# A change to a kernel

A Trainium2 kernel in Tile. Each change is traced through the code before it is run; then its result is given, and at the end why.

## The inputs

The reference program's inputs, by name, type and shape:

~~~text
L0_attn_x: float32 [8, 512, 512]
L0_attn_lora_start_indices: int32 [4]
L0_attn_Wq: float32 [512, 512]
L0_attn_Aq: float32 [4, 16, 512]
L0_attn_Bq: float32 [4, 512, 16]
L0_attn_Wk: float32 [512, 512]
L0_attn_Ak: float32 [4, 16, 512]
L0_attn_Bk: float32 [4, 512, 16]
L0_attn_Wv: float32 [512, 512]
L0_attn_Av: float32 [4, 16, 512]
L0_attn_Bv: float32 [4, 512, 16]
L0_attn_Wo: float32 [512, 512]
L0_attn_Ao: float32 [4, 16, 512]
L0_attn_Bo: float32 [4, 512, 16]
L0_ffn_ln1_w: float32 [512]
L0_ffn_ln2_w: float32 [512]
L0_ffn_Wq: float32 [512, 512]
L0_ffn_Wk: float32 [512, 512]
L0_ffn_Wv: float32 [512, 512]
L0_ffn_Wo: float32 [512, 512]
L0_ffn_A: float32 [512, 16]
L0_ffn_B: float32 [16, 2048]
L0_ffn_W_in_base: float32 [2048, 512]
L0_ffn_W_up_base: float32 [2048, 512]
L0_ffn_W_down: float32 [512, 2048]
~~~

## The kernel

This version passes the check below.

~~~python
from contextlib import ExitStack
import numpy as np
import concourse.bass as bass
import concourse.tile as tile
from concourse import mybir
from concourse.masks import make_identity
F32 = mybir.dt.float32
FPR = mybir.dt.float32r
F16 = mybir.dt.float16
BF = mybir.dt.bfloat16
I32 = mybir.dt.int32
AF = mybir.ActivationFunctionType
ALU = mybir.AluOpType
AX = mybir.AxisListType
ENG = mybir.EngineType
S, D, H, HD, FF, R, NA = 512, 512, 16, 32, 2048, 16, 4
SCALE = 1.0 / float(np.sqrt(np.float32(HD)))
PSHIFT = 10.0 * float(np.log(2.0)) * float(np.sqrt(HD)) / 2.0**14
NEG = -1.0e30
MUNIT = 2.0**14
PREP, DELAY = 2.0, 12.0
WE, MIDX, SLOT = 2.0, 3, 2
WX, WY, WO, WP, WL = 0.3, 1.1, 0.5, 1.0, 2.0
def attn_factory(tc, a, out, NB):
    nc = tc.nc
    V, A, P, T = nc.vector, nc.scalar, nc.gpsimd, nc.tensor
    def f(x):
        return x.bitcast(F32)
    def r(x):
        return x.bitcast(FPR)
    sb = tc.alloc_tile_pool(name="sb", bufs=1)
    ps = tc.alloc_tile_pool(name="ps", bufs=1, space=bass.MemoryType.PSUM)
    dr = tc.alloc_tile_pool(name="dr", bufs=1, space=bass.MemoryType.DRAM)
    cnt = [0]
    def nm(t):
        cnt[0] += 1
        return f"{t}_{cnt[0]}"
    def st(shape, dt, tag, bufs=1):
        return sb.tile(shape, dt, tag=tag, name=nm(tag), bufs=bufs)
    spare = {"on": True, "n": 0}
    def pt(shape, tag="s", bufs=4):
        if tag == "s" and spare["on"]:
            spare["n"] += 1
            tag, bufs = (("s", 4), ("acc0", 1), ("s", 4), ("acc1", 1), ("s", 4), ("gu", 1), ("s", 4))[spare["n"] % 7]
        return ps.tile(shape, F32, tag=tag, name=nm("p" + tag), bufs=bufs)
    def dt_(shape, dt, tag, bufs=1):
        return dr.tile(shape, dt, tag=tag, name=nm("d" + tag), bufs=bufs)
    load = nc.sync.dma_start
    state = {"pe": None}
    def PE(ins):
        state["pe"] = ins.ins
        return ins
    ident = st([128, 128], F32, "ident")
    make_identity(nc, ident)
    identb = st([128, 128], BF, "identb")
    V.tensor_copy(identb, ident)
    mq = st([128, 128], BF, "mq")
    P.memset(mq, 0.0)
    P.affine_select(out=mq, in_=mq, compare_op=ALU.is_ge, fill=NEG, base=0,
                    pattern=[[-1, 128]], channel_multiplier=1)
    mk = st([128, 128], BF, "mk")
    P.memset(mk, 0.0)
    P.affine_select(out=mk, in_=mk, compare_op=ALU.is_ge, fill=NEG, base=0,
                    pattern=[[1, 128]], channel_multiplier=-1)
    ones = st([128, 128], F32, "ones")
    V.memset(ones, 1.0)
    onesb = st([128, 128], BF, "onesb")
    V.memset(onesb, 1.0)
    identh = st([128, 128], F16, "identh")
    V.tensor_copy(identh, ident)
    nb = st([128, 18], F32, "nb")
    load(out=nb, in_=a["nb"])
    cos = st([128, 512], F32, "cos")
    load(out=cos, in_=a["cos"])
    sin = st([128, 512], F32, "sin")
    load(out=sin, in_=a["sin"])
    ln1 = st([128, 4], F32, "ln1")
    load(out=ln1, in_=a["ln1"])
    ln2 = st([128, 4], F32, "ln2")
    load(out=ln2, in_=a["ln2"])
    sc = st([128, 16], F32, "sc")
    NS = 4
    qst = [st([98, 2, 512], F16, f"qst{i}") for i in range(NS)]
    kst = [st([98, 2, 512], F16, f"kst{i}") for i in range(NS)]
    for i in range(NS):
        P.memset(kst[i][96:98], MUNIT)
    bmx = [st([128, 2, 4, 4], F32, f"bmx{i}") for i in range(2)]
    for i in range(2):
        P.memset(bmx[i], -3.0e38)
    vv = st([128, 4, 16, 66], F16, "vv")
    P.memset(vv[:, :, :, 32:33], 1.0)
    def small(shape=(128, 1), dt=F32, tag="sm"):
        n = int(np.prod(shape[1:]))
        return st(list(shape), dt, f"{tag}{n}", 6)
    def rsqrt(x, n):
        i = small((128, n), I32)
        V.tensor_single_scalar(i, x.bitcast(I32), 1, op=ALU.logical_shift_right)
        y = small((128, n), I32)
        V.tensor_scalar(y, i, -1.0, 1597463007.0, ALU.mult, ALU.add)
        y = y.bitcast(F32)
        for _ in range(3):
            t = small((128, n))
            V.scalar_tensor_tensor(t, y, -0.5, y, ALU.mult, ALU.mult)
            t2 = small((128, n))
            V.tensor_tensor(t2, t, x, ALU.mult)
            y2 = small((128, n))
            V.scalar_tensor_tensor(y2, t2, 1.5, y, ALU.add, ALU.mult)
            y = y2
        return y
    def pow2(x, dst, inv):
        V.tensor_single_scalar(dst.bitcast(I32), x.bitcast(I32), 0x7F800000, op=ALU.bitwise_and)
        V.tensor_scalar(inv.bitcast(I32), dst.bitcast(I32), -1.0, 2130706432.0, ALU.mult, ALU.add)
    def psum_all(cols, n):
        p = pt([128, 512])
        T.matmul(p[:, :n], ones, cols, start=True, stop=True)
        o = small((128, 1))
        V.tensor_reduce(o, p[:, :n], AX.X, ALU.add)
        return o
    def pmax_all(col):
        p = pt([128, 512])
        T.transpose(p[0:1, 0:128], col, ident)
        m = small((128, 1))
        V.tensor_reduce(m[0:1], p[0:1, 0:128], AX.X, ALU.max)
        p2 = pt([128, 512])
        T.matmul(p2[:, 0:1], ones[0:1, :], m[0:1], start=True, stop=True)
        o = small((128, 1))
        V.tensor_copy(o, p2[:, 0:1])
        return o
    def sqmax(x):
        t = small((128, 4))
        V.tensor_tensor(t, x, x, ALU.mult)
        m = small((128, 1))
        V.tensor_reduce(m, t, AX.X, ALU.max)
        return pmax_all(m)
    def rownorms(raw, lnw, m):
        p = pt([128, 512])
        for k in range(4):
            q = st([128, 512], BF, "sqb", 2)[:, 0:256]
            A.activation(q, raw[:, k], AF.Square, scale=1.0 if lnw is None else lnw[:, k : k + 1])
            T.matmul(p[:, 0:256], onesb, q, start=k == 0, stop=k == 3)
        V.tensor_reduce(m, p[:, 0:256], AX.X, ALU.max)
    def mm3(p, wh, wl, xh, xl, first, last):
        T.matmul(p, wh, xh, start=first, stop=False)
        T.matmul(p, wh, xl, start=False, stop=False)
        PE(T.matmul(p, wl, xh, start=False, stop=last))
    s_w1 = dt_([4, 2, 128, 2, 4, 256], F32, "w1")
    s_w2 = dt_([3, 2, 128, 2, 4, 256], F16, "w2")
    s_iu = dt_([16, 128, 2, 2, 4, 128], F16, "iu")
    s_wd = dt_([16, 128, 2, 512], F32, "wd")
    s_la = dt_([NA * 128, 512], F32, "la")
    s_lb = dt_([513, 512], F32, "lb")
    s_xn = [dt_([4, 128, 512], F32, f"xn{i}") for i in range(2)]
    sti = small((128, 4), I32)
    load(out=sti, in_=a["starts"])
    stf = small((128, 4))
    V.tensor_copy(stf, sti)
    bi = st([128, 8, 4], I32, "bi")
    P.iota(bi, pattern=[[1, 8], [0, 4]], base=0, channel_multiplier=0)
    bf = st([128, 8, 4], F32, "bf")
    V.tensor_copy(bf, bi)
    cmp_ = st([128, 8, 4], F32, "cmp")
    V.tensor_tensor(cmp_, bf, stf.unsqueeze(1).to_broadcast([128, 8, 4]), ALU.is_ge)
    cn = st([128, 8], F32, "cn")
    V.tensor_reduce(cn, cmp_, AX.X, ALU.add)
    V.tensor_scalar(cn, cn, -1.0, 0.0, ALU.add, ALU.max)
    V.tensor_scalar(cn, cn, float(NA - 1), None, ALU.min)
    pi = small((128, 1), I32)
    P.iota(pi, pattern=[[0, 1]], base=0, channel_multiplier=1)
    pf = small((128, 1))
    V.tensor_copy(pf, pi)
    ia = st([128, 8], F32, "ia")
    V.tensor_scalar(ia, cn, 128.0, pf, ALU.mult, ALU.add)
    idxa = st([128, 8], I32, "idxa")
    V.tensor_copy(idxa, ia)
    ib = st([128, 5, 8], F32, "ib")
    for j in range(5):
        V.tensor_scalar(ib[:, j], cn, nb[:, 13 + j : 14 + j], nb[:, 8 + j : 9 + j], ALU.mult, ALU.add)
    idxb = st([128, 5, 8], I32, "idxb")
    V.tensor_copy(idxb, ib)
    def gather(dst, src, col):
        P.indirect_dma_start(out=dst, out_offset=None, in_=src, in_offset=bass.IndirectOffsetOnAxis(ap=col, axis=0))
    vsq = st([128, 8], F32, "vsq")
    brow = st([128, 1], F32, "brow")
    V.memset(vsq, 0.0)
    def raw_w1(i, g, tag="iu"):
        raw = st([128, 4, 256], F32, tag, 2)
        load(out=raw, in_=a["w1"][i, g])
        return raw
    def prep_w1(i, g, raw):
        if i == 2:
            w = [st([128, 4, 256], F32, "hl", 4) for _ in range(2)]
        else:
            t = st([128, 2, 4, 256], F32, "xT" if i < 2 and g == 1 else "w", 2)
            w = [t[:, 0], t[:, 1]]
        A.copy(r(w[0]), raw)
        V.tensor_tensor(r(w[1]), raw, w[0], ALU.subtract)
        if i == 2:
            junk = st([128, 1024], BF, "t", 4)
            A.activation(junk, raw.rearrange("p k c -> p (k c)"), AF.Square,
                         accum_out=vsq[:, g : g + 1])
        return w
    def keep_w1(i, g, w):
        for z in range(2):
            load(out=s_w1[i, g][:, z], in_=w[z])
    def lora_raw():
        raw = st([128, 1024], F32, "hl", 4)
        load(out=raw, in_=a["la"])
        rb = [st([128, 512], F32, "y", 4) for _ in range(2)]
        for j in range(2):
            load(out=rb[j], in_=a["lb"][:, j])
        return raw, rb
    def prep_lora(raw, rb):
        hi = st([128, 1024], F32, "hl", 4)
        A.copy(r(hi), raw)
        lo = st([128, 1024], F32, "hl", 4)
        V.tensor_tensor(r(lo), raw, hi, ALU.subtract)
        dst = s_la.rearrange("(x p) c -> p x c", x=NA)
        for z, t in ((0, hi), (1, lo)):
            load(out=dst[:, :, 256 * z : 256 * z + 256], in_=t.rearrange("p (x c) -> p x c", x=NA))
        zt = st([128, 512], F32, "t", 4)
        V.memset(zt[0:1], 0.0)
        load(out=s_lb[512:513], in_=zt[0:1])
        for j in range(2):
            hb = st([128, 512], F32, "hq", 4)
            A.copy(r(hb), rb[j])
            lb = st([128, 512], F32, "hq", 4)
            V.tensor_tensor(r(lb), rb[j], hb, ALU.subtract)
            for h in range(2):
                for z, t in ((0, hb), (1, lb)):
                    q = (2 * j + h) * 128 + z * 64
                    load(out=s_lb[q : q + 64], in_=t[64 * h : 64 * h + 64])
    def lora_norms(raw, rb):
        q = st([128, 512], BF, "sqb", 2)
        A.activation(q, rb[0], AF.Square)
        bm = small((128, 8))
        for j in range(2):
            p = pt([128, 512])
            rows = slice(64 * j, 64 * j + 64)
            T.matmul(p, onesb[rows], q[rows], start=True, stop=True)
            V.tensor_reduce(bm[:, j : j + 1], p, AX.X, ALU.max)
        V.tensor_tensor(brow, bm[:, 0:1], bm[:, 1:2], ALU.max)
        rv = raw.rearrange("p (x c) -> p x c", c=64)
        for c0, n, col in ((32, 16, 2), (0, 32, 4)):
            junk = st([128, 1024], BF, "t", 4)
            A.activation(junk[:, 0 : 16 * n].rearrange("p (x c) -> p x c", x=16), rv[:, :, c0 : c0 + n], AF.Square,
                         accum_out=vsq[:, col : col + 1])
        junk = st([128, 1024], BF, "t", 4)
        A.activation(junk[0:64, 0:512], rb[1][0:64], AF.Square, accum_out=vsq[0:64, 3:4])
    vb2 = st([128, 1], F32, "vb2")
    qb2 = st([128, 1], F32, "qb2")
    def exps(ex, s, inv):
        V.tensor_scalar(ex[:, 0:1], inv, inv, SCALE, ALU.mult, ALU.mult)
        V.tensor_scalar(ex[:, 1:2], s, s, PSHIFT, ALU.mult, ALU.mult)
    def query_bound(m):
        w2 = small()
        V.tensor_reduce(w2, m, AX.X, ALU.max)
        ab = small()
        a2 = psum_all(vsq[:, 4:5], 1)
        V.tensor_tensor(ab, a2, brow[:, 0:1], ALU.mult)
        V.tensor_tensor(qb2, ab, w2, ALU.add)
        V.tensor_scalar(qb2, qb2, 4.2, 1e-30, ALU.mult, ALU.max)
    def value_bound():
        wv2 = psum_all(vsq[:, 0:2], 2)
        av2 = psum_all(vsq[:, 2:3], 1)
        bv2 = psum_all(vsq[:, 3:4], 1)
        ab2 = small()
        V.tensor_tensor(ab2, av2, bv2, ALU.mult)
        V.tensor_tensor(vb2, ab2, wv2, ALU.add)
        V.tensor_scalar(vb2, vb2, 2.0, 1e-30, ALU.mult, ALU.max)
    wa = st([128, 2, 4, 112], FPR, "wa")
    ah = st([128, 2, 4, 112], F16, "ah")
    bst = st([112, 1024], FPR, "bst")
    nsq = st([128, 32], F32, "nsq")
    p2 = st([128, 1], F32, "p2")
    i2 = st([128, 1], F32, "i2")
    kept = []
    def keep():
        while kept:
            keep_w1(*kept.pop(0))
            yield PREP
    def prep2():
        k = 0
        for i in range(3):
            for g in range(2):
                raw = st([128, 4, 256], F32, "wd", 2)
                load(out=raw, in_=a["w2"][i, g])
                rownorms(raw, ln1, nsq[:, k : k + 1])
                k += 1
                yield PREP
        b2 = small()
        V.tensor_reduce(b2, nsq[:, 0:6], AX.X, ALU.max)
        V.tensor_scalar(b2, b2, 1.05, 1e-30, ALU.mult, ALU.max)
        pow2(rsqrt(b2, 1), p2, i2)
        V.tensor_scalar(sc[:, 0:4], ln1, p2, 2.0**14, ALU.mult, ALU.mult)
        V.tensor_scalar(sc[:, 5:6], i2, 2.0**-10, None, ALU.mult)
        s7 = small()
        V.tensor_scalar(s7, p2, 2.0**7, None, ALU.mult)
        i7 = small()
        V.tensor_scalar(i7, i2, 2.0**-7, None, ALU.mult)
        exps(sc[:, 12:14], s7, i7)
        for i in range(3):
            for g in range(2):
                raw = st([128, 4, 256], F32, "wd", 2)
                load(out=raw, in_=a["w2"][i, g])
                for kk in range(4):
                    P.tensor_scalar(raw[:, kk], raw[:, kk], sc[:, kk : kk + 1], 1.0, ALU.mult, ALU.mult)
                w = st([128, 2, 4, 256], F16, "iu", 2)
                A.copy(w[:, 0], raw)
                V.tensor_tensor(w[:, 1], raw, w[:, 0], ALU.subtract)
                load(out=s_w2[i, g], in_=w)
                yield PREP
        a112 = st([128, 4, 112], F32, "t", 4)
        load(out=a112, in_=a["a112"])
        wps = pt([128, 4, 128])
        for kk in range(4):
            raw = st([128, 4, 256], F32, "hl", 4)
            rw = raw[:, 0:2].rearrange("p a b -> p (a b)")
            load(out=rw, in_=a["wo2"][:, kk])
            for c in range(4):
                T.matmul(wps[:, c, 0:112], rw[:, c * 128 : c * 128 + 128], a112[:, kk],
                         start=(kk == 0 and c == 0), stop=(kk == 3 and c == 3), skip_group_check=True)
        A.copy(wa[:, 0], wps[:, :, 0:112])
        V.tensor_tensor(wa[:, 1], wps[:, :, 0:112], f(wa[:, 0]), ALU.subtract)
        yield PREP
    def prep3():
        l2m = sqmax(ln2)
        a112 = st([128, 4, 112], F32, "t", 4)
        load(out=a112, in_=a["a112"])
        k = 0
        for q in range(16):
            raw = st([128, 4, 256], F32, "hl", 4)
            rf = raw.rearrange("p a b -> p (a b)")
            load(out=rf, in_=a["wiu"][q])
            junk = st([128, 1024], BF, "t", 4)
            A.activation(junk, rf, AF.Square, accum_out=nsq[:, k : k + 1])
            k += 1
            yield PREP
        junk = st([128, 1024], BF, "t", 4)
        A.activation(junk[:, 0:448], a112.rearrange("p a b -> p (a b)"), AF.Square, accum_out=nsq[:, k : k + 1])
        f2 = psum_all(nsq[:, 0:17], 17)
        b2 = small()
        V.tensor_scalar(b2, f2, l2m, 1e-30, ALU.mult, ALU.max)
        pow2(rsqrt(b2, 1), p2, i2)
        V.tensor_scalar(sc[:, 6:10], ln2, p2, 2.0**14, ALU.mult, ALU.mult)
        V.tensor_scalar(sc[:, 10:11], i2, 2.0**-25, None, ALU.mult)
        V.tensor_scalar(sc[:, 11:12], i2, i2, 2.0**-49, ALU.mult, ALU.mult)
        for kk in range(4):
            P.tensor_scalar(a112[:, kk], a112[:, kk], sc[:, 6 + kk : 7 + kk], 1.0, ALU.mult, ALU.mult)
        A.copy(ah[:, 0], a112)
        V.tensor_tensor(ah[:, 1], a112, ah[:, 0], ALU.subtract)
        raw = st([128, 4, 256], F32, "hl", 4)
        rb = raw.rearrange("p a b -> p (a b)")[0:112]
        load(out=rb, in_=a["bst"])
        o = st([128, 2, 512], F32, "hl", 4)
        oh = o.rearrange("p a b -> p (a b)")[0:112]
        A.copy(r(oh), rb)
        V.scalar_tensor_tensor(bst, oh, nb[0:112, 7:8], rb, ALU.mult, ALU.add)
        yield PREP
    def chain(*gens):
        for g in gens:
            yield from g
    def load_pair(p, dq, dk):
        q, k = qst[p % NS], kst[p % NS]
        for dst, src, order in ((q, dq, (0, 1, 0)), (k, dk, (0, 0, 1))):
            for i, hl in enumerate(order):
                load(out=dst[32 * i : 32 * i + 32], in_=src[hl].rearrange("(h x) t -> x h t", x=32))
    def maxima(p, ex):
        q, k = qst[p % NS], kst[p % NS]
        bm = bmx[p % 2]
        flat = bm.rearrange("p h g s -> p (h g s)")
        for i, grp in enumerate((((0, 3, 0),), ((1, 3, 0),), ((0, 0, 0), (0, 2, 128)), ((1, 0, 0), (1, 2, 128)),
                                 ((0, 1, 0), (1, 1, 256)))):
            ss = pt([128, 512])
            for j, (h, t, off) in enumerate(grp):
                n = 128 * (t + 1)
                T.matmul(ss[:, off : off + n], q[0:96, h, t * 128 : t * 128 + 128], k[0:96, h, 0:n],
                         start=j == 0, stop=False, skip_group_check=True)
                PE(T.matmul(ss[:, off + n - 128 : off + n], identb, mq, start=False, stop=off + n == 512,
                            skip_group_check=True))
            dst = (flat[:, 12:16], flat[:, 28:32], flat[:, 3:7], flat[:, 19:23], bm[:, :, 2, 0:2])[i]
            src = ss.rearrange("p (g c) -> p g c", g=4) if i < 4 else ss.rearrange("p (h g c) -> p h g c", h=2, g=2)
            V.tensor_reduce(dst, src, AX.X, ALU.max)
            if i < 4:
                yield
        mx = st([128, 8], F32, "mx", 2)
        V.tensor_reduce(mx, bm.rearrange("p h g s -> p (h g) s"), AX.X, ALU.max)
        m = st([128, 2, 2, 2], F32, "mneg", 2)
        V.tensor_scalar(m.rearrange("p h b a -> p h a b"), mx.rearrange("p (h a b) -> p h a b", h=2, a=2),
                        -1.0 / MUNIT, ex[:, 1:2], ALU.mult, ALU.add)
        m = m.rearrange("p h b a -> p (h b a)")
        n2 = st([128, 16], F16, "mpc", 2)
        V.tensor_copy(n2[:, 0:8], m)
        V.tensor_tensor(n2[:, 8:16], m, n2[:, 0:8], ALU.subtract)
        yield
        pp = pt([128, 512])
        PE(T.matmul(pp[0:16, 0:128], n2, identh, start=True, stop=True))
        ms = st([16, 128], F16, "ms", 2)
        A.copy(ms, pp[0:16, 0:128])
        for i in range(2):
            load(out=q[96 + i : 97 + i], in_=ms[8 * i : 8 * i + 8])
        yield
    def values(p, ex, O):
        q, k = qst[p % NS], kst[p % NS]
        pv = pt([128, 512], "pv", 1)
        grps = (((0, 0, 0),), ((1, 0, 0),), ((0, 1, 0), (0, 3, 384)), ((1, 1, 0), (1, 3, 384)),
                ((0, 2, 0), (1, 2, 256)))
        first = True
        def products(gi, grp, ph, pl):
            nonlocal first
            for h, kc, off in grp:
                hh = 2 * p + h
                for t in range(kc, 4):
                    o = off + (t - kc) * 128
                    bl = 4 * h + 3 - t
                    c = 65 * bl
                    whole = 65 if bl < 7 else 33
                    T.matmul(pv[:, c : c + whole], ph[:, o : o + 128], vv[:, kc, hh, 0:whole],
                             start=first, stop=False, skip_group_check=True)
                    first = False
                    if bl == 7:
                        T.matmul(pv[:, c : c + 32], ph[:, o : o + 128], vv[:, kc, hh, 33:65],
                                 start=False, stop=False, skip_group_check=True)
                    PE(T.matmul(pv[:, c : c + 33], pl[:, o : o + 128], vv[:, kc, hh, 0:33],
                                start=False, stop=gi == 4 and h == 1 and t == 3, skip_group_check=True))
        prev = None
        for gi, grp in enumerate(grps):
            ss = pt([128, 512])
            for h, kc, off in grp:
                n = 512 - 128 * kc
                T.matmul(ss[:, off : off + n], k[0:98, h, kc * 128 : kc * 128 + 128], q[0:98, h, kc * 128 : 512],
                         start=off == 0, stop=False, skip_group_check=True)
                PE(T.matmul(ss[:, off : off + 128], identb, mk, start=False, stop=off + n == 512,
                            skip_group_check=True))
            p32 = st([128, 512], F32, "p32", 2)
            A.activation(p32, ss, AF.Exp, scale=ex[:, 0:1])
            ph = st([128, 512], F16, "ph", 4)
            A.activation(ph, ss, AF.Exp, scale=ex[:, 0:1])
            pl = st([128, 512], F16, "pl", 4)
            V.tensor_tensor(pl, p32, ph, ALU.subtract)
            yield
            if prev is not None:
                products(*prev)
            prev = (gi, grp, ph, pl)
            if gi < 4:
                yield
        products(*prev)
        rec = st([128, 8], F32, "rec", 2)
        V.reciprocal(rec, bass.AP(pv.tensor, 32, ((512, 128), (65, 8))))
        blk = pv[:, 0:455].rearrange("p (b c) -> p b c", c=65)
        o = st([128, 8, 32], F32, "o", 2)
        A.copy(o, bass.AP(pv.tensor, 0, ((512, 128), (65, 8), (1, 32))))
        V.tensor_tensor(o[:, 0:7], o[:, 0:7], blk[:, :, 33:65], ALU.add)
        c0 = 64 * (p % 2)
        V.tensor_tensor(O[:, :, c0 : c0 + 64].rearrange("p t (j d) -> p j t d", j=2),
                        o.rearrange("p (j t) d -> p j t d", j=2),
                        rec.rearrange("p (j t) -> p j t", j=2).unsqueeze(3).to_broadcast([128, 2, 4, 32]), ALU.mult)
        yield
    def out_transposed(O, dst):
        p = pt([128, 512])
        for t in range(4):
            T.transpose(p[:, t * 128 : t * 128 + 128], O[:, 3 - t, :], ident)
        A.copy(r(dst[:, 0]), p)
        V.tensor_tensor(r(dst[:, 1]), p, dst[:, 0], ALU.subtract)
    def attention(src, ex, oT, mid, late):
        for p in range(3):
            load_pair(p, *src(p))
        x = chain(maxima(0, ex), maxima(1, ex))
        for _ in mid:
            yield WP
            for _ in range(MIDX):
                if next(x, 0) is None:
                    yield WX
        for _ in x:
            yield WX
        O = None
        x = iter(())
        behind_ = []
        for p in range(8):
            if p + 3 < 8:
                if p == 1:
                    for _ in late:
                        yield WP
                load_pair(p + 3, *src(p + 3))
            if p % 2 == 0:
                O = st([128, 4, 128], F32, "O", 2)
            x1 = x
            x = maxima(p + 2, ex) if p + 2 < 8 else iter(())
            for i, _ in enumerate(values(p, ex, O)):
                if i == SLOT:
                    next(x1, None)
                    for q in behind_:
                        out_transposed(*q)
                    behind_ = []
                if p == 0 and i % 2 == 1 and next(late, 0) is None:
                    yield WP
                if i % 2 == 0:
                    yield 0.4 * WY
                    next(x, None)
                yield 0.3 * WY
            if p % 2 == 1:
                oT.append(st([128, 2, 512], F32, "act", 4))
                behind_.append((O, oT[-1]))
                yield WO
        yield WE
        for q in behind_:
            out_transposed(*q)
    def stage1(b, xT):
        lg = st([128, 8, 4, 16], F32, "xt", 3)
        gather(lg.rearrange("p s j c -> p (s j c)"), s_la, idxa[:, b : b + 1])
        la = st([128, 2, 4, 176], F32, "la")
        for j, (c0, n) in enumerate(((0, 3), (48, 3), (96, 2), (128, 3))):
            P.tensor_copy(r(la.rearrange("p z k c -> p (z k) c")[:, :, c0 : c0 + 16 * n].rearrange("p s (n c) -> p s n c", n=n)),
                          r(lg[:, :, j].unsqueeze(2).to_broadcast([128, 8, n, 16])))
        lB = []
        for j in range(4):
            t = st([128, 512], F32, "lb", 4)
            gather(t, s_lb, idxb[:, j, b : b + 1])
            lB.append(t)
        xs = []
        pn = pt([128, 512])
        for k in range(4):
            if b == 0:
                xr = xraw[k]
            else:
                xr = st([128, 512], F32, "xt", 3)
                load(out=xr, in_=a["xT"][b, k * 128 : k * 128 + 128, :])
            x2 = st([128, 2, 512], F32, "act", 4)
            A.copy(r(x2[:, 0]), xr)
            V.tensor_tensor(r(x2[:, 1]), xr, x2[:, 0], ALU.subtract)
            xs.append(x2)
            q = st([128, 512], BF, "sqb", 2)
            A.activation(q, xr, AF.Square)
            T.matmul(pn, onesb, q, start=k == 0, stop=k == 3)
        xm = st([128, 1], F32, "xm", 2)
        V.tensor_reduce(xm, pn, AX.X, ALU.max)
        if b == 0:
            wqk = st([128, 4], F32, "wqk")
            first = {}
            for i, g in raws0:
                first[i, g] = prep_w1(i, g, raws0[i, g])
            for j, raw in enumerate(raws0.values()):
                rownorms(raw, None, wqk[:, j : j + 1])
            lora_norms(*lraw)
        def scale(bound, up):
            b2 = small()
            V.tensor_tensor(b2, xm, bound, ALU.mult)
            V.tensor_scalar(b2, b2, 1e-30, None, ALU.max)
            p = small()
            i = small()
            pow2(rsqrt(b2, 1), p, i)
            o = st([128, 2], F32, "sv", 4)
            V.tensor_scalar(o[:, 0:1], p, up, None, ALU.mult)
            V.tensor_scalar(o[:, 1:2], i, 1.0 / up, None, ALU.mult)
            return o
        if b == 0:
            query_bound(wqk)
        sq = scale(qb2, 2.0**12)
        ex = st([128, 2], F32, "ex", 2)
        exps(ex, sq[:, 0:1], sq[:, 1:2])
        def weights(i, g):
            if b == 0:
                w = first[i, g] if i < 2 else prep_w1(i, g, raw_w1(i, g))
                if i < 3:
                    kept.append((i, g, w))
                else:
                    keep_w1(i, g, w)
                return w
            w = st([128, 2, 4, 256], F32, "w", 2)
            load(out=w, in_=s_w1[i, g])
            return w[:, 0], w[:, 1]
        def project(i, g, dst):
            w = weights(i, g)
            res = []
            for j in range(2):
                p = pt([128, 512])
                cs = slice(j * 128, j * 128 + 128)
                for k in range(4):
                    mm3(p, r(w[0][:, k, cs]), r(w[1][:, k, cs]), r(xs[k][:, 0]), r(xs[k][:, 1]), k == 0, False)
                T.matmul(p, r(lB[i][:, g * 256 + j * 128 : g * 256 + j * 128 + 128]), r(L), start=False, stop=True)
                res.append(p)
                if j == 0:
                    yield
            pa, pb = res
            t1 = st([128, 512], F32, "t", 4)
            t2 = st([128, 512], F32, "t", 4)
            t3 = st([128, 512], F32, "t", 4)
            t4 = st([128, 512], F32, "t", 4)
            V.tensor_tensor(t1, pa, cos, ALU.mult)
            V.tensor_tensor(t3, pa, sin, ALU.mult)
            V.tensor_tensor(t2, pb, sin, ALU.mult)
            V.tensor_tensor(t4, pb, cos, ALU.mult)
            V.tensor_tensor(t1, t1, t2, ALU.subtract)
            V.tensor_tensor(t3, t3, t4, ALU.add)
            d = dt_([2, 128, 2, 512], F16, "bq", 8)
            for o12, o in ((0, t1), (1, t3)):
                hl = st([128, 2, 512], F16, "hq", 4)
                A.activation(hl[:, 0], o, AF.Copy, scale=sq[:, 0:1])
                V.scalar_tensor_tensor(hl[:, 1], o, sq[:, 0:1], hl[:, 0], ALU.mult, ALU.subtract)
                for z in range(2):
                    load(out=d[z][:, o12, :], in_=hl[:, z])
            dst[g] = d
            yield
        p = pt([128, 512])
        for k in range(4):
            mm3(p, r(la[:, 0, k, 0:128]), r(la[:, 1, k, 0:128]), r(xs[k][:, 0]), r(xs[k][:, 1]), k == 0, k == 3)
        lh = st([128, 512], F32, "t", 4)
        A.copy(r(lh), p)
        L = st([128, 512], F32, "L")
        V.scalar_tensor_tensor(r(L), lh, nb[:, 0:1], p, ALU.mult, ALU.add)
        yield WP
        dq = [None, None]
        dk = [None, None]
        for _ in chain(project(0, 0, dq), project(1, 0, dk)):
            yield 0.5 * WP
        wv = []
        for g in range(2):
            wv.append(weights(2, g))
        if b == 0:
            value_bound()
        sv = scale(vb2, 2.0**15)
        def value(t):
            p = pt([128, 512])
            ts = slice(t * 128, t * 128 + 128)
            for g in range(2):
                pg = p[:, g * 256 : g * 256 + 256]
                for k in range(4):
                    xh, xl = r(xs[k][:, 0, ts]), r(xs[k][:, 1, ts])
                    T.matmul(pg, xh, r(wv[g][0][:, k]), start=k == 0 and g == 0, stop=False, skip_group_check=True)
                    T.matmul(pg, xh, r(wv[g][1][:, k]), start=False, stop=False, skip_group_check=True)
                    T.matmul(pg, xl, r(wv[g][0][:, k]), start=False, stop=False, skip_group_check=True)
            T.matmul(p, r(L[:, ts]), r(lB[2]), start=False, stop=False, skip_group_check=True)
            PE(T.matmul(p, r(L[:, ts]), r(lB[3]), start=False, stop=True, skip_group_check=True))
            pr = p.rearrange("p (h d) -> p h d", d=32)
            A.activation(vv[:, t, :, 0:32], pr, AF.Copy, scale=sv[:, 0:1])
            V.scalar_tensor_tensor(vv[:, t, :, 33:65], pr, sv[:, 0:1], vv[:, t, :, 0:32], ALU.mult, ALU.subtract)
        def values_():
            for t in range(4):
                value(t)
                yield
        def late():
            yield from project(0, 1, dq)
            yield from project(1, 1, dk)
        def src(p):
            rows = slice((p % 4) * 64, (p % 4) * 64 + 64)
            return [d[p // 4].rearrange("z x o t -> z (x o) t")[:, rows] for d in (dq, dk)]
        oT = []
        yield from attention(src, ex, oT, values_(), late())
        lbo = st([128, 512], F32, "lb", 4)
        gather(lbo, s_lb, idxb[:, 4, b : b + 1])
        p = pt([128, 512])
        for k in range(4):
            mm3(p[0:48], r(la[:, 0, k, 128:176]), r(la[:, 1, k, 128:176]), r(oT[k][:, 0]), r(oT[k][:, 1]), k == 0, k == 3)
        lh = st([128, 512], F32, "t", 4)
        A.copy(r(lh[0:48]), p[0:48])
        Lo = st([128, 512], F32, "L")
        V.scalar_tensor_tensor(r(Lo[0:48]), lh[0:48], nb[0:48, 5:6], p[0:48], ALU.mult, ALU.add)
        wo = []
        for g in range(2):
            wo.append(weights(3, g))
        mv = st([128, 4, 2], F32, "mv", 2)
        ys = []
        yield WP
        for t in range(4):
            p = pt([128, 512])
            ts = slice(t * 128, t * 128 + 128)
            for g in range(2):
                pg = p[:, g * 256 : g * 256 + 256]
                for k in range(4):
                    xh, xl = r(oT[k][:, 0, ts]), r(oT[k][:, 1, ts])
                    T.matmul(pg, xh, r(wo[g][0][:, k]), start=k == 0 and g == 0, stop=False, skip_group_check=True)
                    T.matmul(pg, xh, r(wo[g][1][:, k]), start=False, stop=False, skip_group_check=True)
                    T.matmul(pg, xl, r(wo[g][0][:, k]), start=False, stop=False, skip_group_check=True)
            PE(T.matmul(p, r(Lo[0:48, ts]), r(lbo[0:48]), start=False, stop=True, skip_group_check=True))
            xt = st([128, 512], F32, "xt", 3)
            load(out=xt, in_=a["x"][b, ts, :])
            y = st([128, 512], F32, "y", 4)
            V.scalar_tensor_tensor(y, p, sv[:, 1:2], xt, ALU.mult, ALU.add)
            bn = small((128, 6))
            V.bn_stats(bn, y)
            V.bn_aggr(mv[:, t], bn)
            ys.append(y)
            yield WP
        rs, rr = norm_scales(mv, True)
        for t in range(4):
            y = ys[t]
            V.tensor_scalar(y, y, mv[:, t, 0:1], rs[:, t : t + 1], ALU.subtract, ALU.mult)
            load(out=s_xn[b % 2][t], in_=y)
            xh = st([128, 512], F32, "t", 4)
            A.activation(xh, y, AF.Copy, scale=rr[:, t : t + 1])
            p = pt([128, 4, 128])
            for c in range(4):
                T.transpose(p[:, c, :], xh[:, c * 128 : c * 128 + 128], ident)
            ts = slice(t * 128, t * 128 + 128)
            A.copy(xT[:, 0, :, ts], p)
            V.tensor_tensor(xT[:, 1, :, ts], p, xT[:, 0, :, ts], ALU.subtract)
            yield WL
    def norm_scales(mv, rms):
        ve = small((128, 4))
        V.tensor_scalar(ve, mv[:, :, 1], 1e-5, None, ALU.add)
        y = rsqrt(ve, 4)
        rs = st([128, 4], F32, "rs", 2)
        V.tensor_copy(rs, y)
        if not rms:
            return rs, None
        t = small((128, 4))
        V.tensor_tensor(t, rs, rs, ALU.mult)
        t2 = small((128, 4))
        V.tensor_tensor(t2, t, mv[:, :, 1], ALU.mult)
        t3 = small((128, 4))
        V.tensor_scalar(t3, t2, 1e-6, None, ALU.add)
        y = rsqrt(t3, 4)
        rr = st([128, 4], F32, "rr", 2)
        V.tensor_scalar(rr, y, 2.0**10, None, ALU.mult)
        return rs, rr
    def stage2(b, xT, U):
        def project(i, g, dst):
            w = st([128, 2, 4, 256], F16, "w", 2)
            load(out=w, in_=s_w2[i, g])
            for j in range(2):
                p = pt([128, 512])
                cs = slice(j * 128, j * 128 + 128)
                for k in range(4):
                    mm3(p, w[:, 0, k, cs], w[:, 1, k, cs], xT[:, 0, k], xT[:, 1, k], k == 0, k == 3)
                hl = st([128, 2, 512], F16, "hq", 4)
                A.activation(hl[:, 0], p, AF.Copy, scale=2.0**-17)
                V.scalar_tensor_tensor(hl[:, 1], p, 2.0**-17, hl[:, 0], ALU.mult, ALU.subtract)
                d = dt_([2, 128, 512], F16, "bk", 16)
                for z in range(2):
                    load(out=d[z], in_=hl[:, z])
                dst.append(d)
                yield
        dq, dk = [], []
        for _ in chain(project(0, 0, dq), project(1, 0, dk)):
            yield 0.5 * WP
        wv = []
        for g in range(2):
            w = st([128, 2, 4, 256], F16, "w", 2)
            load(out=w, in_=s_w2[2, g])
            wv.append(w)
        def value(t):
            p = pt([128, 512])
            ts = slice(t * 128, t * 128 + 128)
            for g in range(2):
                pg = p[:, g * 256 : g * 256 + 256]
                for k in range(4):
                    xh, xl = xT[:, 0, k, ts], xT[:, 1, k, ts]
                    T.matmul(pg, xh, wv[g][:, 0, k], start=k == 0 and g == 0, stop=False, skip_group_check=True)
                    T.matmul(pg, xh, wv[g][:, 1, k], start=False, stop=False, skip_group_check=True)
                    PE(T.matmul(pg, xl, wv[g][:, 0, k], start=False, stop=k == 3 and g == 1, skip_group_check=True))
            pr = p.rearrange("p (h d) -> p h d", d=32)
            A.activation(vv[:, t, :, 0:32], pr, AF.Copy, scale=2.0**-14)
            V.scalar_tensor_tensor(vv[:, t, :, 33:65], pr, 2.0**-14, vv[:, t, :, 0:32], ALU.mult, ALU.subtract)
        def values_():
            for t in range(4):
                value(t)
                yield
        def late():
            yield from project(0, 1, dq)
            yield from project(1, 1, dk)
        oT = []
        yield from attention(lambda p: [d[p // 2][:, (p % 2) * 64 : (p % 2) * 64 + 64] for d in (dq, dk)], sc[:, 12:14], oT, values_(), late())
        p = pt([128, 512])
        for k in range(4):
            mm3(p[0:112], wa[:, 0, k], wa[:, 1, k], r(oT[k][:, 0]), r(oT[k][:, 1]), k == 0, k == 3)
        th = st([128, 512], F32, "t", 4)
        A.activation(th[0:112], p[0:112], AF.Tanh, scale=sc[0:112, 5:6])
        yield WP
        p = pt([128, 512])
        for k in range(4):
            mm3(p[0:112], ah[:, 0, k], ah[:, 1, k], xT[:, 0, k], xT[:, 1, k], k == 0, k == 3)
        u = st([128, 512], F32, "t", 4)
        V.scalar_tensor_tensor(u[0:112], th[0:112], 0.1, p[0:112], ALU.mult, ALU.mult)
        uh = st([128, 512], F32, "t", 4)
        A.copy(r(uh[0:112]), u[0:112])
        V.scalar_tensor_tensor(U, uh[0:112], nb[0:112, 6:7], u[0:112], ALU.mult, ALU.add)
        yield WP
    def chunk(b, hf, fc):
        iu = st([128, 2, 2, 4, 128], F16, "iu", 2)
        wd = st([128, 2, 512], F32, "wd", 2)
        if b == 0 and hf == 0:
            raw = st([128, 4, 256], F32, "hl", 4)
            load(out=raw, in_=a["wiu"][fc].rearrange("p (k c) -> p k c", k=4))
            for kk in range(4):
                P.tensor_scalar(raw[:, kk], raw[:, kk], sc[:, 6 + kk : 7 + kk], 1.0, ALU.mult, ALU.mult)
            src = raw.rearrange("p k (i c) -> p i k c", i=2)
            A.copy(iu[:, :, 0], src)
            V.tensor_tensor(iu[:, :, 1], src, iu[:, :, 0], ALU.subtract)
            load(out=s_iu[fc], in_=iu)
            raw = st([128, 512], F32, "t", 4)
            load(out=raw, in_=a["wd"][fc])
            A.copy(r(wd[:, 0]), raw)
            V.tensor_tensor(r(wd[:, 1]), raw, wd[:, 0], ALU.subtract)
            load(out=s_wd[fc], in_=wd)
        else:
            load(out=iu, in_=s_iu[fc])
            load(out=wd, in_=s_wd[fc])
        return iu, wd
    def stage3(b, xT, U):
        for hf in range(2):
            yield from mlp_half(b, hf, xT, U)
    def mlp_half(b, hf, xT, U):
        acc = [pt([128, 512], f"acc{t}", 1) for t in range(2)]
        prev = None
        hs = slice(hf * 256, hf * 256 + 256)
        def down(fc, gh, gl, wd):
            for tt in range(2):
                ts = slice(tt * 128, tt * 128 + 128)
                p = acc[tt]
                T.matmul(p, gh[:, ts], r(wd[:, 0]), start=fc == 0, stop=False)
                T.matmul(p, gh[:, ts], r(wd[:, 1]), start=False, stop=False)
                T.matmul(p, gl[:, ts], r(wd[:, 0]), start=False, stop=fc == 15)
                yield 0.65
        nxt = chunk(b, hf, 0)
        for fc in range(16):
            iu, wd = nxt
            br = slice(0, 48) if fc < 8 else slice(64, 112)
            bc = slice((fc % 8) * 128, (fc % 8) * 128 + 128)
            p = pt([128, 2, 256], "gu", 1)
            for i in range(2):
                for k in range(4):
                    xh, xl = xT[:, 0, k, hs], xT[:, 1, k, hs]
                    T.matmul(p[:, i], iu[:, i, 0, k], xh, start=k == 0 and i == 0, stop=False, skip_group_check=True)
                    T.matmul(p[:, i], iu[:, i, 0, k], xl, start=False, stop=False, skip_group_check=True)
                    T.matmul(p[:, i], iu[:, i, 1, k], xh, start=False, stop=i == 1 and k == 3,
                             skip_group_check=True)
                    yield 0.33
                if i == 0:
                    T.matmul(p[:, 0], bst[br, bc], U[br, hs], start=False, stop=False, skip_group_check=True)
                    yield 0.11
            th = st([128, 256], F32, "th", 2)
            A.activation(th, p[:, 0], AF.Tanh, scale=sc[:, 10:11])
            w = st([128, 256], F32, "gw", 2)
            V.scalar_tensor_tensor(w, th, 1.0, p[:, 0], ALU.add, ALU.mult)
            g = st([128, 256], F32, "gg", 2)
            V.scalar_tensor_tensor(g, w, sc[:, 11:12], p[:, 1], ALU.mult, ALU.mult)
            gh = st([128, 256], FPR, "gh", 2)
            A.copy(gh, g)
            gl = st([128, 256], FPR, "gl", 2)
            V.tensor_tensor(gl, g, f(gh), ALU.subtract)
            if prev is not None:
                yield from down(*prev)
            prev = (fc, gh, gl, wd)
            if fc < 15:
                nxt = chunk(b, hf, fc + 1)
        yield from down(*prev)
        mv = st([128, 4, 2], F32, "mv", 2)
        V.memset(mv, 1.0)
        zs = []
        for t in range(2):
            xt = st([128, 512], F32, "xt", 3)
            load(out=xt, in_=s_xn[b % 2][2 * hf + t])
            z = st([128, 512], F32, "y", 4)
            V.scalar_tensor_tensor(z, xt, 2.0, acc[t], ALU.mult, ALU.add)
            bn = small((128, 6))
            V.bn_stats(bn, z)
            V.bn_aggr(mv[:, t], bn)
            zs.append(z)
        rs, _ = norm_scales(mv, False)
        for t in range(2):
            V.tensor_scalar(zs[t], zs[t], mv[:, t, 0:1], rs[:, t : t + 1], ALU.subtract, ALU.mult)
            load(out=out[b, hf * 256 + t * 128 : hf * 256 + t * 128 + 128, :], in_=zs[t])
        yield 0.5
    hist = []
    last = {}
    def step(gen):
        end = nc.cur_bb.bb.instructions[-1]
        share = next(gen, None)
        new = nc.cur_bb.bb.instructions
        k = len(new) - 1
        seen = set()
        while new[k] is not end:
            if new[k].engine not in seen:
                seen.add(new[k].engine)
                last[new[k].engine] = new[k]
            k -= 1
        hist.append(dict(last))
        return share
    def behind(gen, marks, engines):
        with ExitStack() as es:
            for e in engines:
                if e in marks:
                    es.enter_context(tc.issue_after(marks[e]))
            return next(gen, None)
    def run(main, filler, slack, engines, due=0.0):
        while True:
            share = step(main)
            if share is None:
                return filler
            due += share
            while filler is not None and due > 0.0:
                c = behind(filler, hist[-slack] if len(hist) >= slack else {}, engines)
                if c is None:
                    filler = None
                else:
                    due -= c
    lraw = lora_raw()
    xraw = []
    for k in range(4):
        t = st([128, 512], F32, "xt" if k < 2 else "O", 3 if k < 2 else 2)
        load(out=t, in_=a["xT"][0, k * 128 : k * 128 + 128, :])
        xraw.append(t)
    raws0 = {(i, g): raw_w1(i, g, "wd" if g else "iu") for g in range(2) for i in range(2)}
    prep_lora(*lraw)
    filler = None
    for b in range(NB):
        xT = st([128, 2, 4, 512], F16, "xT", 2)
        U = st([112, 512], FPR, "U", 2)
        if b == 0:
            for gen, fill in ((stage1(b, xT), chain(keep(), prep2())), (stage2(b, xT, U), prep3())):
                left = run(gen, fill, 3, (ENG.PE, ENG.Activation, ENG.SP), -DELAY)
                for _ in left or ():
                    pass
        else:
            filler = run(chain(stage1(b, xT), stage2(b, xT, U)), filler, 3, (ENG.PE,))
            for _ in filler or ():
                pass
        spare["on"] = False
        filler = stage3(b, xT, U)
    for _ in filler:
        pass
    for p in (dr, ps, sb):
        p.release()
def host(inp):
    g = {k[3:]: np.asarray(v) for k, v in inp.items()}
    x = g["attn_x"]
    nbatch = x.shape[0]
    ar = {"x": np.ascontiguousarray(x), "xT": np.ascontiguousarray(x.transpose(0, 2, 1))}
    ar["starts"] = np.ascontiguousarray(np.broadcast_to(g["attn_lora_start_indices"][None, :], (128, NA)))
    perm = np.array([(8 * gg + h) * 32 + 2 * i + o for gg in range(2) for o in range(2) for h in range(8) for i in range(16)])
    def tileT(w, cols=None):
        t = w.T if cols is None else w.T[:, cols]
        t = t.reshape(4, 128, 2, 256)
        return np.ascontiguousarray(t.transpose(2, 1, 0, 3))
    ar["w1"] = np.stack([tileT(g["attn_Wq"], perm), tileT(g["attn_Wk"], perm), tileT(g["attn_Wv"]), tileT(g["attn_Wo"])])
    ar["w2"] = np.stack([tileT(g["ffn_Wq"]), tileT(g["ffn_Wk"]), tileT(g["ffn_Wv"])])
    la = np.stack([g["attn_A" + c] for c in "qkvo"], axis=1)
    la = la.reshape(NA, 64, 4, 128).transpose(3, 0, 2, 1)
    ar["la"] = np.ascontiguousarray(la).reshape(128, NA, 256)
    bq, bk, bv, bo = [g["attn_B" + c].transpose(0, 2, 1) for c in "qkvo"]
    lb = np.stack([bq[:, :, perm], bk[:, :, perm], bv, bo], axis=2)
    ar["lb"] = np.ascontiguousarray(lb.reshape(64, 2, 2, 512).transpose(2, 0, 1, 3)).reshape(128, 2, 512)
    ar["ln1"] = np.ascontiguousarray(g["ffn_ln1_w"].reshape(4, 128).T)
    ar["ln2"] = np.ascontiguousarray(g["ffn_ln2_w"].reshape(4, 128).T)
    ar["wo2"] = np.ascontiguousarray(g["ffn_Wo"].reshape(4, 128, 512).transpose(1, 0, 2))
    a112 = np.zeros((128, 4, 112), np.float32)
    at = g["ffn_A"].reshape(4, 128, 16).transpose(1, 0, 2)
    bst = np.zeros((112, 1024), np.float32)
    for s in range(3):
        for z in range(2):
            a112[:, :, 64 * z + 16 * s : 64 * z + 16 * s + 16] = at
            bst[64 * z + 16 * s : 64 * z + 16 * s + 16] = g["ffn_B"][:, 1024 * z : 1024 * z + 1024]
    ar["a112"], ar["bst"] = a112, bst
    wi = g["ffn_W_in_base"].reshape(16, 128, 4, 128)
    wu = g["ffn_W_up_base"].reshape(16, 128, 4, 128)
    wiu = np.stack([wi, wu], axis=1)
    ar["wiu"] = np.ascontiguousarray(wiu.transpose(0, 4, 3, 1, 2)).reshape(16, 128, 1024)
    ar["wd"] = np.ascontiguousarray(g["ffn_W_down"].T.reshape(16, 128, 512))
    nb = np.zeros((128, 18), np.float32)
    def low(col, *rows):
        for q in rows:
            nb[q : q + 16, col] = -1.0
    low(0, 16, 64, 112)
    low(5, 16)
    low(6, 16, 80)
    low(7, 32, 96)
    nb[:, 8:13] = 512.0
    for col, parts in enumerate((((0, 0, 0), (16, 0, 0), (32, 0, 1)), ((48, 1, 0), (64, 1, 0), (80, 1, 1)),
                                 ((96, 2, 0), (112, 2, 0)), ((96, 2, 1),), ((0, 3, 0), (16, 3, 0), (32, 3, 1)))):
        for q, j, z in parts:
            nb[q : q + 16, 8 + col] = j * 128 + z * 64 + np.arange(16)
            nb[q : q + 16, 13 + col] = 16.0
    ar["nb"] = nb
    inv = np.float32(10000.0) ** (-np.arange(0, HD, 2, dtype=np.float32) / np.float32(HD))
    ang = np.arange(S, dtype=np.float32)[:, None] * inv.astype(np.float32)[None, :]
    for n, fn in (("cos", np.cos), ("sin", np.sin)):
        t = fn(ang.astype(np.float64)).astype(np.float32).T
        ar[n] = np.ascontiguousarray(np.tile(t, (8, 1)))
    return ar
def build(nc, shapes):
    a = {n: nc.dram_tensor(f"in_{n}", s, mybir.dt.from_np(d), kind="ExternalInput").ap() for n, (s, d) in shapes.items()}
    NB = shapes["x"][0][0]
    out = nc.dram_tensor("out", (NB, S, D), F32, kind="ExternalOutput").ap()
    with tile.TileContext(nc, schedule_with_timeline_sim=True) as tc:
        attn_factory(tc, a, out, NB)
def kernel(**inputs):
    import concourse.bacc as bacc
    from concourse.bass_utils import run_bass_kernel_spmd
    ar = host(inputs)
    nc = bacc.Bacc("TRN2", target_bir_lowering=False, num_devices=1)
    build(nc, {n: (v.shape, v.dtype) for n, v in ar.items()})
    r = run_bass_kernel_spmd(nc, [{f"in_{n}": v for n, v in ar.items()}], core_ids=[0])
    return r.results[0]["out"]
~~~

## The check

Each version is built for the chip and then run in the instruction-level simulator with its race detector on. The run must end, and the outputs must be finite and agree with the reference within bounds. A version can fail by a data race, a semaphore race, a deadlock, NaN or inf, wrong values, a read of memory that it has not written, or a refusal by the build. The simulator fills memory that was never written with NaN and refuses most reads of bytes that still belong to an earlier tile. Tile gives a tile its slot at its first write; tiles of one tag take their slots in the order in which the code first writes them, while other ready work may be reordered; a deadlock over slots is found when the kernel is built.

## Change 1, to the kernel above

~~~diff
--- before.py
+++ after.py
@@ -12,6 +12,7 @@
 AF = mybir.ActivationFunctionType
 ALU = mybir.AluOpType
 AX = mybir.AxisListType
+DBG = 0
 ENG = mybir.EngineType
 S, D, H, HD, FF, R, NA = 512, 512, 16, 32, 2048, 16, 4
 SCALE = 1.0 / float(np.sqrt(np.float32(HD)))
@@ -479,7 +480,7 @@
             if p + 3 < 8:
                 if p == 1:
                     for _ in late:
-                        yield WP
+                        yield 0.5 * WP
                 load_pair(p + 3, *src(p + 3))
             if p % 2 == 0:
                 O = st([128, 4, 128], F32, "O", 2)
@@ -492,7 +493,7 @@
                         out_transposed(*q)
                     behind_ = []
                 if p == 0 and i % 2 == 1 and next(late, 0) is None:
-                    yield WP
+                    yield 0.5 * WP
                 if i % 2 == 0:
                     yield 0.4 * WY
                     next(x, None)
@@ -882,15 +883,18 @@
                     es.enter_context(tc.issue_after(marks[e]))
             return next(gen, None)
     def run(main, filler, slack, engines, due=0.0):
+        tot=[0]
         while True:
             share = step(main)
             if share is None:
+                if DBG: print('left', due, filler is None, tot)
                 return filler
-            due += share
+            due += share; tot[0] += share
             while filler is not None and due > 0.0:
                 c = behind(filler, hist[-slack] if len(hist) >= slack else {}, engines)
                 if c is None:
                     filler = None
+                    if DBG: print('filler done at', tot)
                 else:
                     due -= c
     lraw = lora_raw()
~~~

### Trace

1. The diff, hunk by hunk.
   - `DBG = 0`: a constant.
   - `for _ in late: yield WP` at `p == 1` becomes `0.5 * WP`. No buffer is touched.
   - `next(late, 0) is None` at `p == 0` yields `0.5 * WP`. Only the main/filler interleaving moves, in stage1 and stage2.
   - `run` gains `tot` and guarded prints.

2. `DBG` and `tot`. `share` is tested for None before `tot[0] += share`, and both prints sit behind `if DBG`. No instruction is added, so this closes.

3. Size of the shift. `late()` has two `project` calls with two yields each. They are consumed at p=0, i=1,3,5,7, so `late` is empty at p=1. Each stage loses 4 × 0.5 = 2.0 of due.

4. b=0, stage1: does `keep()` run dry before the late weights are appended?
   - due starts at -12, then +1 (L), +2 (projects), +7.6 (4 values plus 12 maxima steps at 0.3) gives -1.4.
   - i=0 adds 0.77, giving -0.63. i=1 appends (0,1), and +0.5+0.33 gives 0.20. The first pop happens with five entries.
   - i=2 gives -1.03, i=3 gives -0.20. i=4 reaches 0.24 and makes the second pop.
   - i=5 appends (1,1) while three remain, so six pops are made in all.
   
   `keep` plus `prep2` cost 19 × 2 = 38 against about 61 available. The kept `w` and `xT` tiles are therefore read before `weights(3, g)` and the xT writes. Closed.

5. b=0, stage2: is `ah` written before `mm3(... ah ...)`? It is written in the 17th `prep3` step, after 32 is paid. Main has reached -12+2+7.6+44+2+2+2+1 = 48.6 by then. Closed.

6. PSUM rotation at b=0: can a held `pa` on a one-buffer tag meet its own tag again? Between `pa` and its use come one `ss`, one `maxima` tile, `pb`, and at most a few filler tiles, below seven. Closed.

7. b≥1: `run(chain(stage1, stage2), filler, ...)` starts at due 0 with `stage3(b-1)` as filler. Where does a half end against the `y` tiles (4 slots)?
   - Filler half: 16 × (8 × 0.33 + 0.11) = 44.0, plus 16 × 2 × 0.65 = 20.8, total 64.8. The next call writes two `z` tiles with tag `y`, and runs once main exceeds 64.8.
   - Main per pair: `values` yields 10 times, so 5 × 0.44 + 10 × 0.33 = 5.5, and 44 for eight pairs.
   - Main, new: 1 + 2 + 7.6 + 44 + 2 (late) + 2 (WO) + 2 (WE) = 60.6. The `WP` before the t loop makes 61.6. After t=0: 62.6, t=1: 63.6, t=2: 64.6, t=3: 65.6.
   - Main, before the change: 2 more, so t=0: 64.6, t=1: 65.6. The z step came after two `y` tiles, and 2 + 2 = 4 slots sufficed.
   
   Now 64.6 is below 64.8, so the z step comes after t=3, with all four `y` tiles live.

8. Can z wait harmlessly for main to free a slot? Main frees y0 only after `rs, rr = norm_scales(mv, True)`, `V.tensor_scalar(y, y, ...)`, the store and the `xh` activation, all emitted after the filler step.
   - That filler step also runs `rs, _ = norm_scales(mv, False)`. This makes `small((128, 4))` tiles (`sm4`) and an `rs` tile, which depend on `V.bn_aggr(mv[:, t], bn)` of z.
   - Main's `ve = small((128, 4))` has the same tag and is written later in the code. First writes within a tag keep code order, so main's `ve` comes after the filler's `ve`.
   - Cycle: z needs a slot from y0..y3; their release needs main's `rs`; that needs main's `sm4` tiles; those follow the filler's `sm4` tiles; those need z.
   
   Reordering other ready work does not break a same-tag order. The suspicion becomes a finding.

9. The other half-end falls at 65.3 + 64.8 = 130.1. Stage1 totals 73.6 and stage2 61.6, 135.2 in all, so that end falls late in stage2, where main holds no `y` tile. `mv` has two slots for one main and one filler tile. No further fault there.

10. Weighing. The pacing edit adds no unordered access and changes no arithmetic, and the b=0 handoffs hold. At b=1, which any second batch reaches, the z step moves from after two `y` tiles to after four. The slot cycle through `y` and `sm4` is fixed by emission order, so it should surface at build time. The 0.2 margin is far above float rounding. Forecast: deadlock over slots.

Verdict before the run: it deadlocks (chance of passing: 7 in 100).

### Result

The version deadlocked.

~~~text
DeadlockException: Deadlock detected!
Tile mv_2047_9153 (needed by I-9154, InstMemset from kernel.py::848) is waiting for a slot of tag 'mv' of pool 'sb' (bufs=2); all of that tag's slots are held by mv_1533_6671, mv_1555_6839.
Tile wd_1630_7074 (needed by I-7076, InstDMACopy from kernel.py::797) is waiting for a slot of tag 'wd' of pool 'sb' (bufs=2); all of that tag's slots are held by wd_1578_6888, wd_1618_7006.
Tile w_1651_7199 (needed by I-7200, InstDMACopy from kernel.py::739) is waiting for a slot of tag 'w' of pool 'sb' (bufs=2); all of that tag's slots are held by w_1632_7094, w_1639_7143.
Tile y_1557_6843 (needed by I-6844, InstTensorScalarPtr from kernel.py::854) is waiting for a slot of tag 'y' of pool 'sb' (bufs=4); all of that tag's slots are held by y_1536_6710, y_1545_6759, y_1549_6798, y_1553_6834.
Tile lb_2579_11623 (needed by I-11626, InstDMACopy from kernel.py::182) is waiting for a slot of tag 'lb' of pool 'sb' (bufs=4); all of that tag's slots are held by lb_2080_9273, lb_2081_9277, lb_2082_9281, lb_2083_9285.
Tile xt_2051_9162 (needed by I-9163, InstDMACopy from kernel.py::852) is waiting for a slot of tag 'xt' of pool 'sb' (bufs=3); all of that tag's slots are held by xt_1556_6841, xt_1559_6848, xt_2048_9155.
Tile iu_1654_7248 (needed by I-7250, InstDMACopy from kernel.py::796) is waiting for a slot of tag 'iu' of pool 'sb' (bufs=2); all of that tag's slots are held by iu_1617_7005, iu_1629_7073.
If the tiles on a line above must be live at the same time, raise bufs= for their tag or give some of them another tag.
  line 994, in kernel: build(nc, {n: (v.shape, v.dtype) for n, v in ar.items()})
  line 987, in build: with tile.TileContext(nc, schedule_with_timeline_sim=True) as tc:
~~~

## Trying a fix

Steps 7 and 8 found it: `y_1557_6843`, the filler's z, waits while `y_1536_6710`, `y_1545_6759`, `y_1549_6798` and `y_1553_6834` fill four slots. A repair must return 2.0 before the `t` loop; `WE` does so in both stages, keeping the halved yields and adding no buffer.

~~~diff
--- before.py
+++ after.py
@@ -21,5 +21,5 @@
 MUNIT = 2.0**14
 PREP, DELAY = 2.0, 12.0
-WE, MIDX, SLOT = 2.0, 3, 2
+WE, MIDX, SLOT = 4.0, 3, 2
 WX, WY, WO, WP, WL = 0.3, 1.1, 0.5, 1.0, 2.0
 def attn_factory(tc, a, out, NB):
~~~

With `WE` at 4.0 the total is 63.6 before the `t` loop, 64.6 after t=0 and 65.6 after t=1, so z at 64.8 again follows two `y` tiles. The second end, 130.1, stays inside the attention of stage 2. No space is added. The remaining risk is the filler burst at `WE` and its 2.0 lag during attention, which moves waits for `iu`, `wd` and PSUM slots; both look small. Chance of passing: 88 in 100.

The patched version passed the check.

The pass confirms the pacing repair for the check; the patched version was not run on a chip. It cures this deadlock by moving 2.0 of filler due to `WE`, giving up the smaller stage total. "A repair must return 2.0" is too strong: more than 1.2 puts z after at most two `y` tiles, and separate slots at `z = st([128, 512], F32, "y", 4)` would remove the dependence of the `y` slots on pacing, at the price of more space. Stage 2's share was not tested alone.

## Why change 1 failed

The stated tile rule decides: a slot is taken at first write, in code order within a tag, and is released only after the tile's last use. Before the change, the yield weights alone protected these lines: z was emitted after two of main's `y` tiles, so 2 + 2 filled four slots. The return link through the `small((128, 4))` tiles remains likely, because the message does not name that tag.

On a chip. The build stops while the instructions are being ordered, so no program exists and nothing reaches a chip.

The trace in hindsight. Step 7 decided it, by counting where the z step falls among main's output tiles, and the full `y` tag bears it out. Step 8's return path through `norm_scales` remains likely, since the message does not print the `sm4` link. The passing run with that step moved back to after two tiles agrees with both. For the patched version the stage totals become 75.6 and 63.6, and the second half-end stays at 130.1, inside the attention of stage 2.

To carry over. When a change alters yield weights that interleave two generators, recount where each filler step lands against main's live tiles of every shared tag. Then check whether main's release depends on anything that waits for the filler step, such as another shared tag that the filler writes first.
